# A change to a kernel

A Trainium2 kernel in raw Bass. Each change is traced through the code before it is run; then its result is given, and at the end why.

## The inputs

The reference program's inputs, by name, type and shape:

~~~text
L0_attn_hidden_states: float32 [2, 1024, 256]
L0_attn_Wq: float32 [256, 256]
L0_attn_Wk: float32 [256, 256]
L0_attn_Wv: float32 [256, 256]
L0_attn_Wo: float32 [256, 256]
L0_attn_splat_positions: float32 [16, 8, 16]
L0_attn_splat_directions: float32 [16, 8, 16]
L0_attn_splat_log_scales: float32 [16, 8]
L0_attn_splat_log_amplitudes: float32 [16, 8]
L0_attn_directional_strength: float32 []
L0_attn_position_sensitivity: float32 []
L0_attn_gsa_strength: float32 []
L0_ffn_gate_w: float32 [256, 768]
L0_ffn_up_w: float32 [256, 768]
L0_ffn_down_w: float32 [768, 256]
L0_ffn_gate_scale: float32 [768]
L0_ffn_up_scale: float32 [768]
L0_ffn_down_scale: float32 [256]
L1_attn_memory: float32 [256, 128]
L1_attn_Wq: float32 [1024, 256]
L1_attn_Wk: float32 [1024, 128]
L1_attn_Wv: float32 [1024, 128]
L1_attn_Wo: float32 [256, 1024]
L1_attn_log_beta: float32 [8]
L1_attn_g_state: float32 [256]
L1_attn_b_state: float32 [256]
L1_attn_g_mem: float32 [128]
L1_attn_b_mem: float32 [128]
L1_ffn_ln1_w: float32 [256]
L1_ffn_ln2_w: float32 [256]
L1_ffn_kv_d_w: float32 [256, 64]
L1_ffn_q_d_w: float32 [256, 64]
L1_ffn_k_u_w: float32 [64, 128]
L1_ffn_v_u_w: float32 [64, 256]
L1_ffn_q_u_w: float32 [64, 128]
L1_ffn_rope_k_w: float32 [256, 128]
L1_ffn_rope_q_w: float32 [64, 128]
L1_ffn_o_w: float32 [256, 256]
L1_ffn_sh_gate: float32 [256, 128]
L1_ffn_sh_up: float32 [256, 128]
L1_ffn_sh_down: float32 [128, 256]
L1_ffn_r_gate: float32 [7, 256, 128]
L1_ffn_r_up: float32 [7, 256, 128]
L1_ffn_r_down: float32 [7, 128, 256]
L1_ffn_router_w: float32 [256, 7]
L1_ffn_router_b: float32 [7]
~~~

## The kernel

This version passes the check below. Parts that the changes do not touch are left out, as marked.

~~~python
from collections import deque
from contextlib import ExitStack, contextmanager
from itertools import islice
import numpy as np
import concourse.bass as bass
from concourse import mybir
F32 = mybir.dt.float32
F32R = mybir.dt.float32r
BF16 = mybir.dt.bfloat16
U32 = mybir.dt.uint32
ALU = mybir.AluOpType
ACT = mybir.ActivationFunctionType
X_AXIS = mybir.AxisListType.X
P = 128
B, S, D = 2, 1024, 256
T = B * S
NT = T // P
DC = D // P
# ... lines 19 to 33 left out
class Kernel:
    def __init__(self, nc, ctx, ins, out):
        self.nc, self.ctx, self.ins, self.out = nc, ctx, ins, out
# ... lines 37 to 52 left out
    def sems(self, names):
        return [self.sem(n) for n in names.split()]
    def sb(self, name, shape, dt=F32):
        self.n += 1
        return self.scopes[-1].enter_context(self.nc.sbuf_tensor(f"{name}_{self.n}", shape, dt))
# ... lines 58 to 73 left out
class Stage:
# ... lines 75 to 83 left out
    def sp(self, e):
        pass
# ... lines 86 to 153 left out
class FirstNorm(Stage):
# ... lines 155 to 160 left out
            self.xn = [k.sb("xn", [P, D]) for _ in range(2)]
            self.pt = [k.ps("pt", [P, DC, P]) for _ in range(2)]
# ... lines 163 to 167 left out
    def sp(self, e):
        k = self.k
        e.dma_start(k.x[:, 0:NT // 2], k.ins["x_a"]).then_inc(self.x_loaded, 16)
        e.dma_start(k.x[:, NT // 2:], k.ins["x_b"]).then_inc(self.x_loaded, 16)
        e.dma_start(self.wv[:], k.ins["wv0"]).then_inc(self.wv_loaded, 16)
        for n, (tile, name) in enumerate(zip(self.rounding.raw, ("gate_w", "up_w", "down_w"))):
            e.dma_start(tile[:], k.ins[name]).then_inc(self.rounding.loaded, 16)
            if n == 0:
                for weight, source in self.rest.weights():
                    e.dma_start(weight[:], k.ins[source]).then_inc(self.rest.loaded, 16)
        w = self.rounding
        for tile, name in ((w.gs, "gate_s"), (w.us, "up_s"), (w.dsc, "down_s")):
            e.dma_start(tile[:], k.ins[name]).then_inc(w.scales_loaded, 16)
# ... lines 181 to 242 left out
class QueriesAndKeys(Stage):
# ... lines 244 to 270 left out
    def sp(self, e):
        k = self.k
        for n in range(self.ROUNDS):
            i, s = n // 2, n % 2
            scratch, cols = (k.rec_q, k.rec_k)[s], slice((i % 2) * 512, (i % 2) * 512 + 512)
            for c in range(DC):
                e.wait_ge(self.lo_made, 2 * n + c + 1)
                for r, t in ((0, self.hi), (HD, self.lo)):
                    h0 = (i // 2) * H + c * 8
                    e.dma_start(scratch[h0:h0 + 8, r:r + HD, cols], f32(t[s][c][:])).then_inc(self.sent[2 * s + c], 16)
            e.wait_ge(self.f_steps, 6 * (n + 1))
            for r in range(4):
                h0 = (i // 2) * H
                e.dma_start(scratch[h0:h0 + H, 2 * HD + r * NS:2 * HD + (r + 1) * NS, cols],
                            f32(self.fs[s][r][:])).then_inc(self.f_sent[s], 16)
# ... lines 286 to 429 left out
        self.gs, self.us, self.dsc = k.sb("gs", [P, FC]), k.sb("us", [P, FC]), k.sb("dsc", [P, D])
        self.loaded, self.scales_loaded, self.steps = k.sems("loaded scales_loaded steps")
# ... lines 432 to 468 left out
class SwiGLU(Stage):
# ... lines 470 to 479 left out
            self.py = [k.ps("py", [P, D]) for _ in range(2)]
# ... lines 481 to 485 left out
        self.gate_in, self.up_in, self.silu_made, self.fused, self.fh_made, self.fl_made, self.down_in, self.scaled, self.added = k.sems(
            "gate_in up_in silu_made fused fh_made fl_made down_in scaled added")
# ... lines 488 to 521 left out
    def sp(self, e):
        self.first.send(e)
# ... lines 524 to 584 left out
class Together(Stage):
# ... lines 586 to 599 left out
    def sp(self, e):
        for part in self.parts:
            part.sp(e)
# ... lines 603 to 605 left out
class AttentionOperands:
    def __init__(self, k, kinds, scope, early):
# ... lines 608 to 617 left out
        self.loaded = [k.sem("loaded") for _ in range(3)]
# ... lines 619 to 629 left out
    def load(self, k, e, g):
        p = g % 3
        for w, (_, tile, at, first) in enumerate(self.of):
            u, q, keys = self.head(g, w), self.qs[p][:, tile, :], self.ks[p][:, tile, :]
            for t, r, src, n in ((q, 0, k.rec_q, 32), (q, 32, k.rec_q, 16), (keys, 0, k.rec_k, 16), (keys, 16, k.rec_k, 32)):
                e.dma_start(f32(t[at + r:at + r + n, :]), src[u, first:first + n, :]).then_inc(self.loaded[p], 16)
class AttentionStart(Stage):
# ... lines 637 to 645 left out
    def sp(self, e):
        t = self.t
        self.records.wait_stored(e)
        for p in range(t.early):
            e.wait_ge(self.made, 2 * (p + 1))
            t.load(self.k, e, p)
# ... lines 652 to 684 left out
class FirstMaxima:
    def __init__(self, k):
# ... lines 687 to 689 left out
        self.x_in, self.x_read, self.steps, self.whole, self.sent = k.sems("x_in x_read steps whole sent")
        self.px = None
    def product(self, e, n):
        if n:
            e.wait_ge(self.x_read, n)
        else:
            e.wait_ge(self.ops.loaded[0], 16 * self.ops.PARTS)
# ... lines 697 to 704 left out
    def row(self, e):
# ... lines 706 to 709 left out
        e.tensor_tensor(most[:, 0, 3::-2, :], most[:, 0, 3::-2, :], most[:, 0, 0:3:2, :],
                        ALU.subtract).then_inc(self.whole, 1)
# ... lines 712 to 730 left out
class Attention(Stage):
# ... lines 732 to 734 left out
    def __init__(self, k, operands, t, records, begun=None):
        self.k, self.ops, self.t, self.records = k, operands, t, records
        self.begun, self.before = begun, 0 if begun is None else 1
        self.order = self.ORDERS[operands.nk]
        self.vals, self.heads = k.vals, k.heads
        (self.x_in, self.x_read, self.max_whole, self.max_steps, self.row_sent, self.scored, self.exp_made, self.cut,
         self.summed, self.po_read, self.rec_steps, self.head_out) = k.sems(
            "x_in x_read max_whole max_steps row_sent scored exp_made cut summed po_read rec_steps head_out")
        self.place_made = k.sem("place_made")
        self.loaded = operands.loaded
# ... lines 745 to 765 left out
    def schedule(self):
        groups, n = self.ops.groups, len(self.blocks)
        if self.begun is None:
# ... lines 769 to 771 left out
        for g in range(groups):
            ahead = self.maxima(g + 1) if g + 1 < groups else iter(())
# ... lines 774 to 777 left out
            for what in self.order if g else self.first():
# ... lines 779 to 781 left out
                elif what == "m":
                    yield from islice(ahead, 1)
# ... lines 784 to 821 left out
    def sp(self, e):
        k, tl, t = self.k, self.ops, self.t
        for what, g, _, _ in self.units:
            if what == "load":
                if g < 3:
                    e.wait_ge(self.place_made, 2 * (g + 1 - tl.early))
                else:
                    e.wait_ge(self.scored, 48 * (g - 2))
                if g == tl.groups // B:
                    self.records.wait_stored(e)
                tl.load(k, e, g)
# ... lines 833 to 838 stand in the diff
            e.wait_ge(self.begun.sent, 16)
        e.wait_ge(self.row_sent, 16 * (tl.groups - self.before))
    def places(self, g, what, arg):
        at = self.units.index((what, g, None, arg))
        return sum(u[0] in ("max", "rows", "turn") for u in self.units[:at + 1])
    def pe(self, e):
        k, tl, ops = self.k, self.t, self.ops
        places, scores, maxed, std_place = 0, 0, -1, {}
        for what, g, w, arg in self.units:
# ... lines 848 to 851 left out
            if what == "max":
                if g > maxed:
                    e.wait_ge(self.loaded[p], 16 * ops.PARTS * (g // 3 + 1))
# ... lines 855 to 868 left out
            elif what == "scores":
# ... lines 870 to 873 left out
                if scores % 48 == 0:
                    if g or self.begun is None:
                        e.wait_ge(self.row_sent, 16 * (g + 1 - self.before))
                    else:
                        e.wait_ge(self.begun.sent, 16)
# ... lines 879 to 881 left out
                e.matmul(tl.pss[scores % 3][:, 512 - width:512], ops.ks[p][at:at + STACK + 1, tile, j * P:(j + 1) * P],
                         ops.qs[p][at:at + STACK + 1, tile, q1 - width:q1], start=fresh, stop=True,
                         skip_group_check=not fresh).then_inc(self.scored, 1)
# ... lines 885 to 906 left out
    def act(self, e):
        tl, n = self.t, len(self.blocks)
        scores = 0
        for what, g, w, arg in self.units:
            if what == "scores":
                width, _ = self.width(arg)
                e.wait_ge(self.scored, scores + 1)
# ... lines 914 to 923 left out
    def dve(self, e):
        tl = self.t
        places, turns, rec, most_steps = 0, 0, Steps(self.rec_steps), Steps(self.max_steps)
        for what, g, w, arg in self.units:
# ... lines 928 to 933 left out
            elif what == "rows":
# ... lines 935 to 937 left out
                if self.ops.nk == 2:
                    most_steps(least)
                    e.wait_ge(self.max_steps, most_steps.n)
                    e.tensor_tensor(most[:, 0, 3::-2, :], most[:, 0, 3::-2, :], most[:, 0, 0:3:2, :],
                                    ALU.subtract).then_inc(self.max_whole, 1)
# ... lines 943 to 990 left out
class OutputAndMemory(Stage):
    def __init__(self, k):
# ... lines 993 to 999 stand in the diff
            self.wq, self.wo = (k.sb(n, [P, HH, D]) for n in ("wq", "wo"))
            self.wk, self.wv = (k.sb(n, [P, HH, P]) for n in ("wk", "wv"))
# ... lines 1002 to 1005 left out
            self.pk, self.pv = k.ps("pk", [P, NM]), k.ps("pv", [P, NM])
            self.pa = [[k.ps("pa", [P, 2, D]) for _ in range(3)]]
# ... lines 1008 to 1026 stand in the diff
            e.wait_ge(self.o_made, t + 1)
            if t >= 3:
                e.wait_ge(self.added, t - 2)
            for c in range(DC):
                x = e.transpose(self.py[t % 3][:, 0, c * P:(c + 1) * P], self.o[t % 4][:, c * P:(c + 1) * P], k.ident[:])
            x.then_inc(self.turned, 1)
        def keys(h):
            if h:
                e.wait_ge(self.kt_made, h)
# ... lines 1036 to 1042 stand in the diff
                turn(t + 1)
            e.wait_ge(self.ot_made, t + 1)
            products(e, self.py[t % 3][:, 1], [(self.ot[t % 4][:, c, :], self.w[:, c, :])
                                               for c in range(DC)]).then_inc(self.y_in, 1)
        e.wait_ge(self.mem_normed, MC)
# ... lines 1048 to 1050 left out
        e.wait_ge(self.loaded, 128)
        e.wait_ge(self.mt_made, 1)
        e.wait_ge(self.added, NT)
# ... lines 1054 to 1068 left out
    def act(self, e):
        k = self.k
        for t in range(NT):
            if t == 12:
                e.wait_ge(self.mem_var, 1)
                half_root(k, e, self.mm.var).then_inc(self.mem_root, 1)
                e.wait_ge(self.loaded, 128)
                e.activation(self.beta[:], self.beta[:], ACT.Exp).then_inc(self.beta_made, 1)
            e.wait_ge(self.turned, t + 1)
            if t >= 4:
                e.wait_ge(self.y_in, t - 3)
            e.activation(self.ot[t % 4][:], self.py[t % 3][:, 0].rearrange("p (c q) -> p c q", c=DC),
                         ACT.Copy).then_inc(self.ot_made, 1)
        e.wait_ge(self.beta_halved, 1)
# ... lines 1083 to 1098 left out
        half_root(k, e, k.hop_scale).then_inc(self.h_roots, 1)
        half_root(k, e, k.rms).then_inc(self.h_roots, 1)
    def dve(self, e):
        k = self.k
        mem, of_x, of_h = Steps(self.mem_steps), Steps(self.x_steps), Steps(self.h_steps)
        for t in range(NT):
            if t == 8:
                e.wait_ge(self.loaded, 128)
                self.mm.start(e, self.mem, mem, range(MC))
                self.mm.finish(e, mem, self.mem_var)
            if t == 14:
                e.wait_ge(self.mem_root, 1)
                mem(e.reciprocal(self.mm.var[:], self.mm.var[:]))
                e.wait_ge(self.beta_made, 1)
                e.tensor_scalar(self.beta[:], self.beta[:], 0.5, None, ALU.mult).then_inc(self.beta_halved, 1)
                e.wait_ge(self.mem_steps, mem.n)
                for m in range(MC):
                    e.tensor_scalar(self.mn[:, m, :], self.mem[:, m, :], self.mm.mean[:, m:m + 1], self.mm.var[:, m:m + 1],
                                    ALU.subtract, ALU.mult).then_inc(self.mem_normed, 1)
            e.wait_ge(self.y_in, t + 1)
            e.tensor_tensor(k.x[:, t, :], k.x[:, t, :], self.py[t % 3][:, 1], ALU.add).then_inc(self.added, 1)
            if t:
                e.wait_ge(self.added, t)
# ... lines 1122 to 1124 left out
        e.wait_ge(self.added, NT)
# ... lines 1126 to 1137 left out
        for h in range(HH):
            for t in (2 * h, 2 * h + 1):
                e.tensor_scalar(k.h[:, t, :], k.x[:, t, :], self.mx.mean[:, t:t + 1], self.mx.var[:, t:t + 1],
                                ALU.subtract, ALU.mult).then_inc(self.h_made, 1)
# ... lines 1142 to 1149 left out
        of_h(e.tensor_copy(k.hop_mean[:], mean[:]))
        of_h(e.tensor_tensor(mean[:], mean[:], mean[:], ALU.mult))
        of_h(e.tensor_copy(k.hop_scale[:], var[:]))
        e.wait_ge(self.h_steps, of_h.n)
        e.tensor_tensor(k.rms[:], mean[:], var[:], ALU.add).then_inc(self.h_squares, 1)
        for n, root in enumerate((k.hop_scale, k.rms)):
            e.wait_ge(self.h_roots, n + 1)
            of_h(e.reciprocal(root[:], root[:]))
    def pool(self, e):
        for t in range(NT):
            if t >= 4:
                e.wait_ge(self.turned, t - 3)
            e.tensor_copy(self.o[t % 4][:].rearrange("p (h d) -> p h d", h=H),
                          self.heads[:, t // QT * H:(t // QT + 1) * H, t % QT, :]).then_inc(self.o_made, 1)
class Hopfield(Stage):
# ... lines 1165 to 1173 left out
                 26: [(22, 0), (22, 1)], 27: [(23, 0)]}
    def __init__(self, k):
        self.k = k
# ... lines 1177 to 1183 stand in the diff
            self.sw = [k.sb("sw", [P, 2, HH, NM]) for _ in range(self.CHAINS + 1)]
            self.ra, self.rp = [k.sb("ra", [P, NM, 2]) for _ in range(7)], [k.sb("rp", [P, NM, 2]) for _ in range(6)]
            self.top = [k.sb("top", [P, 16, 8]) for _ in chains]
# ... lines 1187 to 1190 left out
            self.tau = [k.sb("tau", [P, 16]) for _ in range(3)]
            self.m2, self.root, self.rec = ([k.sb(n, [P, w, 16]) for w in (1, 2)] for n in "m2 root rec".split())
            self.inv, self.w, self.y = (k.sb(n, [P, 2, 16]) for n in "inv w y".split())
# ... lines 1194 to 1203 stand in the diff
            "least_made first_made joint_made first_asked joint_asked first_root joint_root move_made next_move_made")
        self.summed, self.spread_made, self.pool_steps = k.sems("summed spread_made pool_steps")
    def tile(self, g, i):
        return 2 * (g % 4 + 4 * (g // 12)) + i
# ... lines 1208 to 1211 left out
    def wait_negated(self, e, g, r):
        if r == 0:
            e.wait_ge(self.least_made, g + 1)
        elif r == 1:
            e.wait_ge(self.first_made, g + 1)
# ... lines 1217 to 1233 left out
        return [[] for _ in range(self.PAIRS + 1)]
    def view(self, g, q):
# ... lines 1236 to 1245 stand in the diff
        def turn(g, q):
            n = 8 * g + q
            e.wait_ge(self.cut_made, n + 1)
            if n >= 2:
                e.wait_ge(self.wt_made, n - 1)
            if q < 2 and self.begins(g + 4):
                e.wait_ge(self.xt_made, self.tile(g + 4, q) + 1)
            for h in range(2):
                for c in range(2):
                    x = e.transpose(self.pt[n % 2][:, 2 * h + c, :], self.view(g, q)[:, h, c * P:(c + 1) * P], k.ident[:])
            x.then_inc(self.turned, 1)
        def scores(g, i, half):
            n, step = 4 * g + 2 * i + half, g // 4 % 3
            if n >= 2:
                e.wait_ge(self.s_made, n - 1)
            if step:
                e.wait_ge(self.wt_made, 8 * (g - 4) + 4 * i + 2 * half + 2)
            else:
                e.wait_ge(self.xt_made, 2 * (g % 4 + 4 * (g // 12)) + i + 1)
            rhs = k.again if step else k.to_scores
            for h in range(4):
                for c in range(2):
                    lhsT = self.turned_view(g - 4, i, 4 * half + h, c) if step else self.xt[g % 4][:, i, c, :]
                    x = e.matmul(self.pss[n % 2][:, h, :], lhsT, rhs[:, 4 * half + h, c, :], start=c == 0, stop=c == 1)
            x.then_inc(self.scored, 1)
        def result(g, i, h):
# ... lines 1272 to 1277 left out
                             start=(h, c) == (0, 0), stop=(h, c) == (HH - 1, 1))
            if h == HH - 1:
# ... lines 1280 to 1286 stand in the diff
                e.wait_ge(self.wt_made, 8 * (g - 4))
            for c in range(DC):
                x = e.transpose(self.pt[i][:, c, :], self.xn[n % 2][:, c * P:(c + 1) * P], k.ident[:])
            x.then_inc(self.state_in, 1)
        for i in range(2):
            state(0, i)
        for beat in range(-1, self.n + 3):
            results, q = self.results(beat), 0
            for what in self.PE_ORDER:
# ... lines 1296 to 1304 left out
                elif what == "x":
                    if self.begins(beat + 2):
                        for i in range(2):
                            state(beat + 2, i)
                elif beat + 1 < self.n:
                    scores(beat + 1, *divmod("abcd".index(what), 2))
    def act(self, e):
        e.drain()
        ra = 0
        def relus(g, r, q, n):
            self.wait_negated(e, g, r)
            if n >= 7:
                e.wait_ge(self.ra_read, n - 6)
# ... lines 1318 to 1320 left out
            x.then_inc(self.ra_made, 1)
# ... lines 1322 to 1328 left out
        def square(g, q):
            n = 8 * g + q
            e.wait_ge(self.turned, n + 1)
            e.activation(self.view(g, q).rearrange("p h n -> p (h n)"), self.pt[n % 2][:].rearrange("p a t -> p (a t)"),
                         ACT.Square).then_inc(self.wt_made, 1)
        def scores(g, i, half):
            n = 4 * g + 2 * i + half
            e.wait_ge(self.scored, n + 1)
            if self.ends(g - 5):
                e.wait_ge(self.y_in, self.tile(g - 5, i) + 1)
            e.activation(self.sw[g % 5][:, i, 4 * half:4 * half + 4, :], self.pss[n % 2][:], ACT.Copy).then_inc(self.s_made, 1)
        def cut(g, q):
# ... lines 1341 to 1344 left out
            x.then_inc(self.cut_made, 1)
# ... lines 1346 to 1372 left out
    def pool(self, e):
        e.drain()
        k = self.k
        e.memset(self.carry[:], 1.0).then_inc(self.consts, 1)
        for n in range(8):
            e.memset(self.share[:, n:n + 1], -1.0 / (n + 1)).then_inc(self.consts, 1)
            e.memset(self.spread[:, n:n + 1], (n + 1) ** -0.5).then_inc(self.consts, 1)
        e.wait_ge(self.consts, 17)
        e.memset(self.carry[:].rearrange("p (h n) -> p h n", n=8)[:, :, 0], 0.0).then_inc(self.consts, 1)
        rp, taus = 0, 0
        def state(g):
            for i in range(2):
                n = self.tile(g, i)
                if n >= 2:
                    e.wait_ge(self.state_in, n - 1)
                e.tensor_scalar(self.xn[n % 2][:], k.h[:, n, :], k.hop_mean[:, n:n + 1], k.hop_scale[:, n:n + 1],
                                ALU.subtract, ALU.mult).then_inc(self.xn_made, 1)
        def most(g, r):
            nonlocal rp, taus
            self.wait_negated(e, g, r)
            e.tensor_scalar(self.tau[r][:], self.negated(g, r), -1.0, 0.0, ALU.mult, ALU.add).then_inc(self.tau_made, 1)
# ... lines 1394 to 1398 left out
            e.wait_ge(self.tau_made, taus)
            for q in range(self.BY_ACT, self.PAIRS):
                if rp >= 6:
                    e.wait_ge(self.rp_read, rp - 5)
# ... lines 1403 to 1405 left out
                x.then_inc(self.rp_made, 1)
                rp += 1
        def spread(g):
            e.wait_ge(self.summed, g + 1)
            e.tensor_tensor(self.sums[:], self.sums[:], self.share[:].unsqueeze(1).to_broadcast([P, 16, 8]),
                            ALU.mult).then_inc(self.pool_steps, 1)
# ... lines 1412 to 1418 stand in the diff
                most(rounds[2], 2)
            if 1 <= beat <= self.n:
                spread(beat - 1)
            if 1 in rounds:
                most(rounds[1], 1)
            if self.begins(beat + 1):
                state(beat + 1)
            if 0 in rounds:
                most(rounds[0], 0)
    def start(self, e, g):
        e.wait_ge(self.top_made, 16 * (g + 1))
# ... lines 1430 to 1435 left out
    def first_step(self, e, g, step, read_a, read_p):
# ... lines 1437 to 1441 left out
        e.wait_ge(self.ra_read, read_a)
        e.wait_ge(self.rp_read, read_p)
# ... lines 1444 to 1455 left out
        at = step(e.tensor_tensor(root, z, root, ALU.subtract))
# ... lines 1457 to 1461 left out
        e.scalar_tensor_tensor(self.neg[then][:, 1], move, -1.0 / NM, neg, ALU.mult, ALU.add).then_inc(self.first_made, 1)
    def joint_step(self, e, beat, step, read_a, read_p):
# ... lines 1464 to 1472 left out
        e.wait_ge(self.ra_read, read_a)
        e.wait_ge(self.rp_read, read_p)
# ... lines 1475 to 1489 left out
        at = step(e.tensor_tensor(y, z_old, z, ALU.subtract))
# ... lines 1491 to 1520 left out
        e.scalar_tensor_tensor(new_neg, new_move, -1.0 / NM, neg, ALU.mult, ALU.add).then_inc(self.joint_made, 1)
    def dve(self, e):
        e.drain()
# ... lines 1524 to 1530 stand in the diff
                pass
        def moments(g, r, between):
            st = self.st[(g + 1 + r) % 2][:, r]
            pool, act = range(self.BY_ACT, self.PAIRS), range(self.BY_ACT)
            for q in [*pool, *act] if r != 1 else [*act, *pool]:
                if q < self.BY_ACT:
                    e.wait_ge(self.ra_made, self.bn_a + 1)
                    e.bn_stats(st[:, q, :], self.ra[self.bn_a % 7][:].rearrange("p n h -> p (n h)")).then_inc(self.ra_read, 1)
                    self.bn_a += 1
                else:
                    e.wait_ge(self.rp_made, self.bn_p + 1)
                    e.bn_stats(st[:, q, :], self.rp[self.bn_p % 6][:].rearrange("p n h -> p (n h)")).then_inc(self.rp_read, 1)
# ... lines 1543 to 1546 left out
        def largest(g, i, half, between):
            n = 4 * g + 2 * i + half
            e.wait_ge(self.s_made, n + 1)
            for h in range(4 * half, 4 * half + 4):
                e.max(self.top[g % 4][:, 8 * i + h, :], self.sw[g % 5][:, i, h, :]).then_inc(self.top_made, 1)
                next(between, None)
        def state(g, i):
            n = self.tile(g, i)
            e.wait_ge(self.state_in, n + 1)
# ... lines 1556 to 1563 stand in the diff
            e.wait_ge(self.y_in, n + 1)
            e.tensor_tensor(k.x[:, n, :], k.x[:, n, :], self.pz[i][:], ALU.add).then_inc(self.y_out, 1)
        for i in range(2):
            state(0, i)
        late = iter(())
        for beat in self.beats():
# ... lines 1570 to 1583 left out
            if w is not None:
                largest(w, 0, 0, joint)
            if self.begins(beat + 1):
                for i in range(2):
                    state(beat + 1, i)
            if w is not None:
# ... lines 1590 to 1596 left out
            if w is not None:
# ... lines 1598 to 1601 left out
class LatentProjections(Stage):
    PARTS = ((0, 0), (1, 0), (0, 1), (1, 1))
    stores_go_on = True
    def __init__(self, k, operands, place):
# ... lines 1606 to 1610 left out
        with k.scope():
# ... lines 1612 to 1615 left out
            self.xn = [k.sb("xn", [P, D]) for _ in range(8)]
# ... lines 1617 to 1619 left out
            self.pt = [k.ps("pt", [P, DC, P]) for _ in range(2)]
# ... lines 1621 to 1623 left out
        (self.ln_loaded, self.wd_loaded, self.w_loaded, self.rope_loaded, self.hi_made, self.lo_made, self.xn_by_dve,
         self.xn_by_act, self.turned, self.xh_made, self.xl_made, self.vals_clear, self.cleared, self.down, self.dh_made,
         self.dl_made, self.a_in, self.b_in, self.ta_made, self.tb_made, self.summed, self.th_made, self.tl_made,
         self.v_in, self.v_out) = k.sems(
            "ln_loaded wd_loaded w_loaded rope_loaded hi_made lo_made xn_by_dve xn_by_act turned xh_made xl_made vals_clear "
# ... lines 1629 to 1632 left out
    def sp(self, e):
        k, ops = self.k, self.operands
        e.dma_start(self.ln1[:], k.ins["ln1_w"]).then_inc(self.ln_loaded, 16)
        for n, src, _ in self.names:
            e.dma_start(self.raw[n][:], k.ins[src]).then_inc(self.wd_loaded if n == "wd" else self.w_loaded, 16)
        for tile, src in ((self.cos, "rope_cos"), (self.sin, "rope_sin")):
            e.dma_start(tile[:], k.ins[src][:, 0:S]).then_inc(self.rope_loaded, 16)
        for i in range(NB):
            for n, (s, c) in enumerate(self.PARTS):
                scratch, h0 = (k.rec_q, k.rec_k)[s], (i // 2) * H + c * 8
                e.wait_ge(self.tl_made, 4 * i + n + 1)
                for r, t in ((0, self.th), (HD, self.tl)):
                    e.dma_start(scratch[h0:h0 + 8, r:r + HD, (i % 2) * 512:(i % 2) * 512 + 512],
                                f32(t[n])).then_inc(self.sent[n], 16)
            if i == 1:
                for n in range(4):
                    e.wait_ge(self.sent[n], 64)
                e.wait_ge(self.cleared, 2)
                ops.load(k, e, 0)
        for g in range(1, ops.early):
            e.wait_ge(self.cleared, 2 * (g + 1))
            ops.load(k, e, g)
# ... lines 1655 to 1657 left out
    def pe(self, e):
        k, hi, lo = self.k, self.hi, self.lo
        def turn(t):
# ... lines 1661 to 1668 left out
            x.then_inc(self.turned, 1)
# ... lines 1670 to 1722 left out
    def act(self, e):
        k = self.k
        def high(t):
            i, ts = t // 4, slice(t % 4 * P, (t % 4 + 1) * P)
            e.wait_ge(self.turned, t + 1)
# ... lines 1728 to 1732 left out
        def norm(t):
            if t >= 8:
                e.wait_ge(self.turned, t - 7)
            e.activation(self.xn[t % 8][:], k.h[:, t, :], ACT.Copy, scale=k.rms[:, t:t + 1]).then_inc(self.xn_by_act, 1)
# ... lines 1737 to 1760 left out
        e.wait_ge(self.w_loaded, 16 * (len(self.names) - 1))
# ... lines 1762 to 1787 left out
    def dve(self, e):
        k = self.k
        def low(t):
            i, ts = t // 4, slice(t % 4 * P, (t % 4 + 1) * P)
            e.wait_ge(self.xh_made, DC * (t + 1))
            for c in range(DC):
                e.scalar_tensor_tensor(self.xl[i % 2][:, c, ts], self.pt[t % 2][:, c, :], self.ln1[:, c:c + 1],
                                       f32(self.xh[i % 2][:, c, ts]), ALU.mult, ALU.subtract).then_inc(self.xl_made, 1)
        def latents(i):
            e.wait_ge(self.dh_made, i + 1)
            e.tensor_tensor(self.dl[i % 2][:], self.pd[:], f32(self.dh[i % 2][:]), ALU.subtract).then_inc(self.dl_made, 1)
        def turned(i, n):
# ... lines 1800 to 1807 left out
        def rest(i, n):
            m = 4 * i + n
            e.wait_ge(self.th_made, m + 1)
            e.scalar_tensor_tensor(self.tl[n], self.ta[m % 2][:], 1.0 if self.PARTS[n][0] else HD ** -0.5,
                                   f32(self.th[n]), ALU.mult, ALU.subtract).then_inc(self.tl_made, 1)
        for t in range(4):
            e.tensor_scalar(self.xn[t][:], k.h[:, t, :], k.rms[:, t:t + 1], None, ALU.mult).then_inc(self.xn_by_dve, 1)
# ... lines 1815 to 1817 left out
        for m, (n, _, _) in enumerate(self.names):
            e.wait_ge(self.hi_made, m + 1)
            e.tensor_tensor(self.lo[n][:], self.raw[n][:], f32(self.hi[n][:]), ALU.subtract).then_inc(self.lo_made, 1)
# ... lines 1821 to 1860 left out
class OutputAndExperts(Stage):
    TURN, LOGITS = 9, 11
    def __init__(self, k):
# ... lines 1864 to 1866 left out
        with k.scope():
# ... lines 1868 to 1874 left out
            self.xn = [k.sb("xn", [P, D]) for _ in range(8)]
# ... lines 1876 to 1883 left out
            with k.scope():
# ... lines 1885 to 1887 left out
                self.pt = [k.ps("pt", [P, DC, P]) for _ in range(2)]
# ... lines 1889 to 1891 left out
            self.py = [k.ps("py", [P, D]) for _ in range(4)]
        (self.wo_loaded, self.small_loaded, self.loaded, self.dw_loaded, self.o_made, self.o_turned, self.ot_made,
         self.o_in, self.added, self.stats, self.var_made, self.squares, self.root_made, self.rms_made, self.xn_made,
         self.turned, self.xh_made, self.xl_made, self.xs_made, self.logits_in, self.logits_out, self.hi_made,
         self.lo_made, self.steps, self.sig_made, self.gate_in, self.up_in, self.silu_made, self.fused, self.h_added,
         self.y_in, self.y_read, self.dh_made, self.dl_made, self.zh_made, self.zl_made, self.shared) = k.sems(
            "wo_loaded small_loaded loaded dw_loaded o_made o_turned ot_made o_in added stats var_made squares root_made "
            "rms_made xn_made turned xh_made xl_made xs_made logits_in logits_out hi_made lo_made steps sig_made gate_in "
            "up_in silu_made fused h_added y_in y_read dh_made dl_made zh_made zl_made shared")
    def sp(self, e):
        k = self.k
        e.dma_start(self.wo[:], k.ins["lat_o"]).then_inc(self.wo_loaded, 16)
        for tile, name in ((self.ln2, "ln2_w"), (self.rb, "router_b"), (self.rw, "router_w")):
            e.dma_start(tile[:], k.ins[name]).then_inc(self.small_loaded, 16)
        for tile, name in ((self.g, "moe_gate"), (self.u, "moe_up")):
            e.dma_start(tile[:], k.ins[name]).then_inc(self.loaded, 16)
        e.dma_start(self.dw[:], k.ins["moe_down"]).then_inc(self.dw_loaded, 16)
    def steps_before(self):
        return range(NT + self.LOGITS)
    def pe(self, e):
        k = self.k
        def turn(t):
            e.wait_ge(self.o_made, t + 1)
            if t >= 4:
                e.wait_ge(self.added, t - 3)
# ... lines 1917 to 1923 stand in the diff
            t = u
            if t + 2 < NT:
# ... lines 1926 to 1931 stand in the diff
            if 0 <= t < NT:
                e.wait_ge(self.xn_made, t + 1)
                if t >= 2:
                    e.wait_ge(self.xl_made, DC * (t - 1))
                for c in range(DC):
                    x = e.transpose(self.pt[t % 2][:, c, :], self.xn[t % 8][:, c * P:(c + 1) * P], k.ident[:])
                x.then_inc(self.turned, 1)
# ... lines 1939 to 1947 left out
        e.wait_ge(self.added, NT)
        e.wait_ge(self.xl_made, DC * NT)
        e.wait_ge(self.logits_out, NT)
        def down(m):
# ... lines 1952 to 1956 left out
            for t in range(4):
# ... lines 1958 to 1960 left out
                products(e, self.py[t][:], [(zh[:, ts], self.dh[:, n, :]), (zh[:, ts], self.dl[:, n, :]),
                                            (zl[:, ts], self.dh[:, n, :])]).then_inc(self.y_in, 1)
# ... lines 1963 to 1979 left out
    def act(self, e):
        k = self.k
        for u in self.steps_before():
            t = u
            if t < NT:
# ... lines 1985 to 1987 left out
                e.activation(self.ot[t % 4][:], self.po[t % 4][:, 0].rearrange("p (c q) -> p c q", c=DC),
                             ACT.Copy).then_inc(self.ot_made, 1)
# ... lines 1990 to 1993 left out
            if 0 <= b < NT // 4 and u % 4 == 3:
                e.wait_ge(self.rms_made, b + 1)
                for t in range(4 * b, 4 * b + 4):
                    if t >= 8:
                        e.wait_ge(self.turned, t - 7)
                    e.activation(self.xn[t % 8][:], k.h[:, t, :], ACT.Copy, scale=k.rms[:, t:t + 1]).then_inc(self.xn_made, 1)
            t = u - self.TURN
            if 0 <= t < NT:
                if t == 0:
                    e.wait_ge(self.small_loaded, 48)
                e.wait_ge(self.turned, t + 1)
                for c in range(DC):
                    e.activation(self.xh[:, c, t * P:(t + 1) * P], self.pt[t % 2][:, c, :], ACT.Copy,
                                 scale=self.ln2[:, c:c + 1]).then_inc(self.xh_made, 1)
            if u == 5 or u == 8:
                e.wait_ge(self.loaded, 32)
# ... lines 2010 to 2016 left out
        for m in range(NB * NE):
# ... lines 2018 to 2023 left out
            if m >= 3:
                e.wait_ge(self.y_in, 4 * (m - 2))
# ... lines 2026 to 2059 left out
    def dve(self, e):
# ... lines 2061 to 2066 left out
        for u in self.steps_before():
            t = u
            if t < NT:
                e.wait_ge(self.o_in, t + 1)
                e.tensor_tensor(k.h[:, t, :], k.h[:, t, :], self.po[t % 4][:, 1], ALU.add).then_inc(self.added, 1)
            t = u - 1
            if 0 <= t < NT:
                e.wait_ge(self.added, t + 1)
# ... lines 2075 to 2086 left out
            if 0 <= t < NT:
                e.wait_ge(self.xh_made, DC * (t + 1))
                for c in range(DC):
                    e.scalar_tensor_tensor(self.xl[:, c, t * P:(t + 1) * P], self.pt[t % 2][:, c, :], self.ln2[:, c:c + 1],
                                           f32(self.xh[:, c, t * P:(t + 1) * P]), ALU.mult,
                                           ALU.subtract).then_inc(self.xl_made, 1)
# ... lines 2093 to 2099 left out
        def down(m):
            i, n = m // NE, m % NE
            for t in range(4):
                u = 4 * i + t
                col = self.wts[:, u, n - 1:n] if n else self.total[:, u:u + 1]
                e.wait_ge(self.y_in, 4 * m + t + 1)
# ... lines 2106 to 2131 left out
    def pool(self, e):
        k = self.k
        for t in range(NT):
            e.tensor_copy(self.o[t][:].rearrange("p (h d) -> p h d", h=H),
                          self.heads[:, t // QT * H:(t // QT + 1) * H, t % QT, :]).then_inc(self.o_made, 1)
        for m, (lo, raw, hi) in enumerate(((self.gl, self.g, self.gh), (self.ul, self.u, self.uh))):
            e.wait_ge(self.hi_made, m + 1)
            for n in range(NE):
                w = slice(n * P, (n + 1) * P)
                e.tensor_tensor(lo[:, :, w], raw[:, :, w], f32(hi[:, :, w]), ALU.subtract).then_inc(self.lo_made, 1)
# ... lines 2142 to 2147 left out
        def low(m):
            e.wait_ge(self.zh_made, m + 1)
            if m >= 3:
                e.wait_ge(self.y_in, 4 * (m - 2))
            e.tensor_tensor(self.zl[m % 3][:], self.hz[m % 3][:], f32(self.zh[m % 3][:]), ALU.subtract).then_inc(self.zl_made, 1)
        def add(t):
            e.tensor_tensor(k.x[:, t, :], k.x[:, t, :], k.h[:, t, :], ALU.add).then_inc(self.h_added, 1)
        def low_down(n):
            e.tensor_tensor(self.dl[:, n, :], self.dw[:, n, :], f32(self.dh[:, n, :]), ALU.subtract).then_inc(self.dl_made, 1)
# ... lines 2157 to 2159 left out
        e.wait_ge(self.added, NT)
# ... lines 2161 to 2174 left out
class Store(Stage):
    def __init__(self, k):
        self.k, self.stored = k, k.sem("stored")
    def sp(self, e):
# ... lines 2179 to 2188 stand in the diff
    k.hop_mean, k.hop_scale, k.rms = k.sb("hop_mean", [P, NT]), k.sb("hop_scale", [P, NT]), k.sb("rms", [P, NT])
    out = [Constants(k)]
    with ExitStack() as kept:
        with k.scope():
            k.blend = k.sb("blend", [P, 4, 4])
            opening = FirstMaxima(k)
            with ExitStack() as held:
                with k.scope():
# ... lines 2197 to 2201 left out
                        out += [FirstNorm(k, rest, weights), rest]
                    operands = AttentionOperands(k, ["std", "gsa"], held, 2)
                    opening.ops = operands
# ... lines 2205 to 2210 stand in the diff
            k.again, k.to_out = (k.sb_right(kept, n, [P, HH, 2, NM], F32) for n in ("again", "to_out"))
            through = k.used()
            last = OutputAndMemory(k)
# ... lines 2214 to 2228 left out
def two_layer_kernel(nc, ins, out):
    with ExitStack() as ctx:
        k = Kernel(nc, ctx, ins, out)
# ... lines 2232 to 2253 left out
        def sync(e):
            for n, stage in enumerate(todo):
                if stage.stores_go_on:
                    e.sem_inc(k.stage_end, 1)
                stage.sp(e)
# ... lines 2259 to 2266 left out
def layout(a):
# ... lines 2268 to 2278 left out
    o["wv0"], o["wo0"] = rows(f["L0_attn_Wv"].T), rows(f["L0_attn_Wo"].T)
    pos, dirs = f["L0_attn_splat_positions"], f["L0_attn_splat_directions"]
    for name, t in (("splat_pos", pos), ("splat_dir", dirs), ("neg_half", None)):
        m = np.zeros((D, H * NS), np.float32)
        for h in range(H):
            m[h * HD:(h + 1) * HD, h * NS:(h + 1) * NS] = -0.5 if t is None else t[h].T
# ... lines 2285 to 2333 left out
def kernel(**inputs):
# ... lines 2335 to 2338 left out
    ins = {n: nc.dram_tensor("in_" + n, a.shape, mybir.dt.from_np(a.dtype), kind="ExternalInput").ap()
# ... lines 2340 to 2344 left out
~~~

## The check

Each version is built for the chip and then run in the instruction-level simulator with its race detector on. The run must end, and the outputs must be finite and agree with the reference within bounds. A version can fail by a data race, a semaphore race, a deadlock, NaN or inf, wrong values, a read of memory that it has not written, or a refusal by the build. The simulator fills memory that was never written with NaN and refuses most reads of bytes that still belong to an earlier tile.

## Change 1, to the kernel above

~~~diff
--- before.py
+++ after.py
@@ -833,6 +833,8 @@
             elif what == "rows":
                 e.wait_ge(self.x_read, self.places(g, "rows", None))
                 e.dma_start(rows_of(tl, g), f32(t.rows[g % 2][:])).then_inc(self.row_sent, 16)
+        if self.begun is not None:
+            e.dma_start(k.ahead[:], k.ins["wo0"]).then_inc(k.ahead_loaded, 16)
         for p in range(3):
             e.wait_ge(self.loaded[p], 16 * tl.PARTS * len(range(p, tl.groups, 3)))
         if self.begun is not None:
@@ -993,7 +995,7 @@
         self.k = k
         self.heads = k.heads
         with k.scope():
-            self.w = k.sb("w", [P, DC, D])
+            self.w = k.ahead
             self.o = [k.sb("o", [P, D]) for _ in range(4)]
             self.ot = [k.sb("ot", [P, DC, P]) for _ in range(4)]
             self.mem = k.sb("mem", [P, MC, P])
@@ -1008,19 +1010,21 @@
             with k.scope():
                 self.py = [k.ps("py", [P, 2, D]) for _ in range(3)]
             self.pa.append([k.ps("pa", [P, 2, D]) for _ in range(3)])
-        (self.w_loaded, self.loaded, self.o_made, self.turned, self.ot_made, self.y_in, self.added, self.mem_steps,
+        (self.loaded, self.o_made, self.turned, self.ot_made, self.y_in, self.added, self.mem_steps,
          self.mem_var, self.mem_root, self.beta_made, self.beta_halved, self.mem_normed, self.mem_turned, self.mt_made,
          self.k_in, self.kt_made, self.vt_made, self.folded, self.a_out, self.c_out, self.x_steps, self.x_var,
          self.x_root, self.h_made, self.h_steps, self.h_squares, self.h_roots) = k.sems(
-            "w_loaded loaded o_made turned ot_made y_in added mem_steps mem_var mem_root beta_made beta_halved mem_normed "
+            "loaded o_made turned ot_made y_in added mem_steps mem_var mem_root beta_made beta_halved mem_normed "
             "mem_turned mt_made k_in kt_made vt_made folded a_out c_out x_steps x_var x_root h_made h_steps h_squares "
             "h_roots")
     def sp(self, e):
-        e.dma_start(self.w[:], self.k.ins["wo0"]).then_inc(self.w_loaded, 16)
         for tile, name in ((self.mem, "memory"), (self.gm, "g_mem"), (self.bm, "b_mem"), (self.beta, "log_beta"),
                            (self.wk, "hop_k"), (self.wv, "hop_v"), (self.wq, "hop_q"), (self.wo, "hop_o")):
             e.dma_start(tile[:], self.k.ins[name]).then_inc(self.loaded, 16)
+        e.dma_start(self.k.gs[:], self.k.ins["g_state"]).then_inc(self.k.state_loaded, 16)
+        e.dma_start(self.k.bs[:], self.k.ins["b_state"]).then_inc(self.k.state_loaded, 16)
         e.wait_ge(self.loaded, 128)
+        e.wait_ge(self.k.state_loaded, 32)
     def pe(self, e):
         k = self.k
         def turn(t):
@@ -1036,7 +1040,7 @@
                 e.wait_ge(self.vt_made, h)
             e.matmul(self.pk[:], self.wk[:, h, :], self.mt[:], start=True, stop=True)
             e.matmul(self.pv[:], self.wv[:, h, :], self.mt[:], start=True, stop=True).then_inc(self.k_in, 1)
-        e.wait_ge(self.w_loaded, 16)
+        e.wait_ge(k.ahead_loaded, 16)
         turn(0)
         for t in range(NT):
             if t + 1 < NT:
@@ -1177,7 +1181,6 @@
         self.n = self.CHAINS * self.GROUPS * self.STEPS
         chains = range(self.CHAINS)
         with k.scope():
-            self.gs, self.bs = k.sb("gs", [P, DC]), k.sb("bs", [P, DC])
             self.carry, self.share, self.spread = k.sb("carry", [P, 128]), k.sb("share", [P, 8]), k.sb("spread", [P, 8])
             self.xn = [k.sb("xn", [P, D]) for _ in range(2)]
             self.xt = [k.sb("xt", [P, 2, DC, P]) for _ in chains]
@@ -1194,10 +1197,10 @@
             self.pss = [k.ps("pss", [P, 4, NM]) for _ in range(2)]
             self.pt = [k.ps("pt", [P, 4, P]) for _ in range(2)]
             self.pz = [k.ps("pz", [P, D]) for _ in range(2)]
-        (self.loaded, self.consts, self.tau_made, self.xn_made, self.state_in, self.xt_made, self.scored, self.s_made, self.top_made,
+        (self.first_made, self.consts, self.tau_made, self.xn_made, self.state_in, self.xt_made, self.scored, self.s_made, self.top_made,
          self.ra_made, self.rp_made, self.ra_read, self.rp_read, self.cut_made, self.turned, self.wt_made,
          self.y_in, self.y_out, self.math) = k.sems(
-            "loaded consts tau_made xn_made state_in xt_made scored s_made top_made ra_made rp_made ra_read rp_read cut_made "
+            "first_made consts tau_made xn_made state_in xt_made scored s_made top_made ra_made rp_made ra_read rp_read cut_made "
             "turned wt_made y_in y_out math")
         (self.least_made, self.first_made, self.joint_made, self.first_asked, self.joint_asked, self.first_root,
          self.joint_root, self.move_made, self.next_move_made) = k.sems(
@@ -1236,10 +1239,6 @@
         return self.sw[g % 5][:, q // 4, 2 * (q % 4):2 * (q % 4) + 2, :]
     def turned_view(self, g, i, h, c):
         return self.sw[g % 5][:, i, h, c * P:(c + 1) * P]
-    def sp(self, e):
-        e.dma_start(self.gs[:], self.k.ins["g_state"]).then_inc(self.loaded, 16)
-        e.dma_start(self.bs[:], self.k.ins["b_state"]).then_inc(self.loaded, 16)
-        e.wait_ge(self.loaded, 32)
     def pe(self, e):
         e.drain()
         k = self.k
@@ -1280,7 +1279,10 @@
                 x.then_inc(self.y_in, 1)
         def state(g, i):
             n = self.tile(g, i)
-            e.wait_ge(self.xn_made, n + 1)
+            if n < 2:
+                e.wait_ge(self.first_made, n + 1)
+            else:
+                e.wait_ge(self.xn_made, n - 1)
             if n >= 2:
                 e.wait_ge(self.xt_made, n - 1)
             if g >= 4:
@@ -1412,7 +1414,6 @@
             e.wait_ge(self.pool_steps, g + 1)
             e.tensor_tensor(self.sums[:], self.sums[:], self.spread[:].unsqueeze(1).to_broadcast([P, 16, 8]),
                             ALU.add).then_inc(self.spread_made, 1)
-        state(0)
         for beat in self.beats():
             rounds = {r: g for g, r in self.rounds(beat)}
             if 2 in rounds:
@@ -1524,7 +1525,11 @@
         k = self.k
         step = Steps(self.math)
         self.bn_a, self.bn_p = 0, 0
-        e.wait_ge(self.loaded, 32)
+        for i in range(2):
+            n = self.tile(0, i)
+            e.tensor_scalar(self.xn[n % 2][:], k.h[:, n, :], k.hop_mean[:, n:n + 1], k.hop_scale[:, n:n + 1],
+                            ALU.subtract, ALU.mult).then_inc(self.first_made, 1)
+        e.wait_ge(k.state_loaded, 32)
         e.wait_ge(self.consts, 18)
         def finish(ops):
             for _ in ops:
@@ -1556,8 +1561,8 @@
             if g >= 12:
                 e.wait_ge(self.scored, 4 * (g - 11))
             for c in range(DC):
-                x = e.tensor_scalar(self.xt[g % 4][:, i, c, :], self.pt[i][:, c, :], self.gs[:, c:c + 1],
-                                    self.bs[:, c:c + 1], ALU.mult, ALU.add)
+                x = e.tensor_scalar(self.xt[g % 4][:, i, c, :], self.pt[i][:, c, :], k.gs[:, c:c + 1],
+                                    k.bs[:, c:c + 1], ALU.mult, ALU.add)
             x.then_inc(self.xt_made, 1)
         def result(g, i):
             n = self.tile(g, i)
@@ -1917,7 +1922,6 @@
             for c in range(DC):
                 x = e.transpose(self.po[t % 4][:, 0, c * P:(c + 1) * P], self.o[t][:, c * P:(c + 1) * P], k.ident[:])
             x.then_inc(self.o_turned, 1)
-        e.wait_ge(self.wo_loaded, 16)
         turn(0)
         turn(1)
         for u in self.steps_before():
@@ -1926,6 +1930,8 @@
                 turn(t + 2)
             if t < NT:
                 e.wait_ge(self.ot_made, t + 1)
+                if t == 0:
+                    e.wait_ge(self.wo_loaded, 16)
                 products(e, self.po[t % 4][:, 1], [(self.ot[t % 4][:, c, :], self.wo[:, c, :])
                                                    for c in range(DC)]).then_inc(self.o_in, 1)
             t = u - self.TURN
@@ -2179,10 +2185,12 @@
         e.dma_start(self.k.out, self.k.x[:]).then_inc(self.stored, 16)
         e.wait_ge(self.stored, 16)
 def stages(k):
+    k.ahead_loaded, k.state_loaded = k.sems("ahead_loaded state_loaded")
     first = k.used()
     k.rec_q = k.nc.dram_tensor("rec_q", [B * H, REC, S], F32, kind="Internal").ap()
     k.rec_k = k.nc.dram_tensor("rec_k", [B * H, REC, S], F32, kind="Internal").ap()
     k.x = k.sb("x", [P, NT, D])
+    k.gs, k.bs = k.sb("gs", [P, DC]), k.sb("bs", [P, DC])
     k.vals = k.sb("vals", [P, NT, H, 32])
     place = k.vals[:].rearrange("p t h d -> p (t h d)")
     k.h, half = place[:, 0:NT * D].rearrange("p (t d) -> p t d", t=NT), place[:, NT * D:]
@@ -2205,6 +2213,7 @@
                     start = AttentionStart(k, operands, rest)
                     out.append(Together(start, SwiGLU(k, weights, start, opening)))
                 k.heads = k.sb("heads", [P, B * H, QT, HD])
+                k.ahead = k.sb("ahead", [P, DC, D])
                 with k.scope():
                     out.append(Attention(k, operands, AttentionTiles(k, operands), rest, opening))
             k.to_scores = half.rearrange("p (h m n) -> p h m n", h=HH, m=2)
~~~

### Trace

1. Hunks in order.
- Attention.sp: a `wo0` DMA into `k.ahead`, +16 on `k.ahead_loaded`, after the unit loop.
- OutputAndMemory: `self.w` becomes `k.ahead`; `w_loaded` goes; sp loads `k.gs` and `k.bs` (`state_loaded`, 32); PE waits on `ahead_loaded`.
- Hopfield: local `gs`, `bs`, `loaded` and sp go; a name `first_made` enters the first `k.sems` tuple; PE `state` splits its wait at n = 2; pool's `state(0)` goes; DVE makes the first two `xn` tiles.
- OutputAndExperts: the `wo_loaded` wait moves behind the first turns.
- `stages`: two semaphores, `k.gs`/`k.bs`, and `k.ahead` [128, 2, 256].

2. Lifetime of `k.ahead`. It is made beside `k.heads`, outside the inner `with k.scope()` holding Attention, so it goes on `scopes[-1]`, the scope around the body that also builds `last = OutputAndMemory(k)`. It survives as `k.heads` does. It costs 2048 B per partition during Attention, and `w` of equal size disappears later. The full total is not printed. The shape [P, DC, D] matches the old `w`, so the DMA source fits.

3. Is the early DMA safe over bytes of the SwiGLU stage? It is issued on the sync queue after every load and rows unit. Those waited on `place_made`, `scored` and `x_read` of Attention itself. The stage boundary lines are left out, but this DMA comes later on the queue than accesses already depending on Attention's work. AttentionTiles is constructed after `k.ahead` and cannot share its bytes.

4. Completion of that load. Attention.sp does not wait for it, but PE has `e.wait_ge(k.ahead_loaded, 16)` before `turn(0)` and the first `products` using `self.w`. One DMA feeds that semaphore, and the full 16 means landed, as the Trainium skill's DMA page says. `opening` is passed as `begun`, so the guarded line is issued. Closed by the PE wait.

5. `k.gs` and `k.bs`. Two DMAs add 32; OutputAndMemory.sp waits 32 and Hopfield DVE waits `k.state_loaded` 32 before any `state(g, i)`. Their total is awaited, not a partial count. They are allocated beside `k.x`, so no scope frees them. `self.gs` in the SwiGLU weights is another attribute on another object. Sound.

6. `wo_loaded`. PE `turn` reads `self.o[t]` and `k.ident`, not `self.wo`. The first read of `self.wo` is `products` at t = 0, directly behind the moved wait. Nothing is lost.

7. Pool's removed `state(0)`. It used to make tiles 0 and 1, two increments of `xn_made`. Now the first pool increment belongs to tile 2. PE for n = 2 waits `xn_made >= 1`, n = 3 waits 2, n = 15 waits 14. `tile(g, i)` gives 0..7 for g = 0..3 and 8..15 for g = 12..15, so 14 pool tiles match. Pool's rewrite of `xn[0]` for n = 2 waits `state_in >= 1`, raised by the PE transpose of tile 0, which itself waited for DVE. The slots are ordered.

8. DVE's new operands. `e.drain()` leads `dve`; `k.h`, `hop_mean` and `hop_scale` are SBUF and were written by DVE in OutputAndMemory, so the drain covers that engine's writes. `tensor_scalar` with two [P, 1] fp32 scalars is the form pool used. PE at n = 0 waits `first_made >= 1`, at n = 1 waits 2. Which semaphore is that name bound to?

9. The first tuple assigns `self.first_made` from its string. The next statement is `(self.least_made, self.first_made, self.joint_made, ...) = k.sems("least_made first_made joint_made ...")`. It rebinds the same attribute. The semaphore from the first tuple is therefore orphaned, and `self.first_made` everywhere means the one raised at the end of `first_step`: `e.scalar_tensor_tensor(self.neg[then][:, 1], ...).then_inc(self.first_made, 1)`. Methods run after construction, so the DVE prologue raises this one as well.

10. Does sharing break the PE? Its waits for 1 and 2 come from the prologue, first in DVE program order, before any `first_step`. PE starts correctly. Every increment is by DVE in order, so the count has one incrementing sequence, which argues against a semaphore race as the first label.

11. The other readers: `wait_negated` has `elif r == 1: e.wait_ge(self.first_made, g + 1)`. For g = 0 the threshold is 1. Before the change only the end of `first_step` for group 0 could reach 1. Now the first prologue `tensor_scalar` reaches it. For g = 1 the threshold 2 is met by the prologue too. For g = 5 the threshold 6 is met once four first steps, groups 0..3, are done; the step that writes group 5's vector would be the eighth increment. Every round-1 wait runs two groups early to the last group, though never too late, so there is no hang here.

12. What the early wait exposes. ACT's `relus(g, 1, q, n)` and pool's `most(g, 1)` use `negated(g, 1)`; pool reads it in `e.tensor_scalar(self.tau[r][:], self.negated(g, r), -1.0, 0.0, ...)`. The body of `negated` is left out, but the guard and the `neg[then][:, 1]` write pair them. Could another wait order them? `rp_read`, `ra_read` concern the relu slots and are raised by `bn_stats`, which for group g round 0 precedes `first_step`, not its end. `first_asked`/`first_root` is a handshake in the middle of the step, before the final `scalar_tensor_tensor`. Pool's `spread` waits on `summed`, whose place in the DVE order is left out; on pool it may order some group, but ACT shows no such wait. No printed line restores the edge for ACT.

13. Consequence: ACT and pool read round-1 thresholds while DVE still has to write them, an SBUF read against a DVE write with no semaphore between. For the first groups the bytes may be unwritten, giving NaN, and for later ones stale. Both follow from the same missing order.

14. Weighing. The loads, lifetimes and counts of the other hunks close. The certain fault is the double binding of `first_made`, loosening the round-1 wait by two. With the race detector on, the unordered read and write of `neg` should be named first; an unwritten read or NaN is the nearest alternative, wrong values behind it. Forecast: a data race in Hopfield.

Verdict before the run: it fails with a data race (chance of passing: 3 in 100).

### Result

The version read memory that it had not written, or went out of bounds.

~~~text
RuntimeError: Attempt to read data for sbuf tensor neg_344 (id: 212) accessed memory that's potentially conflicting with
  - f2_73 (line 57, 
~~~

## Trying a fix

Step 9 found the double binding; steps 11 and 12 give the early reads. The message names `neg_344`, read while its bytes still belong to `f2_73`, so no write of `neg` came first. The text is cut after `line 57`. The prologue needs a semaphore name of its own.

~~~diff
--- before.py
+++ after.py
@@ -1198,8 +1198,8 @@
             self.pt = [k.ps("pt", [P, 4, P]) for _ in range(2)]
             self.pz = [k.ps("pz", [P, D]) for _ in range(2)]
-        (self.first_made, self.consts, self.tau_made, self.xn_made, self.state_in, self.xt_made, self.scored, self.s_made, self.top_made,
+        (self.xn_begun, self.consts, self.tau_made, self.xn_made, self.state_in, self.xt_made, self.scored, self.s_made, self.top_made,
          self.ra_made, self.rp_made, self.ra_read, self.rp_read, self.cut_made, self.turned, self.wt_made,
          self.y_in, self.y_out, self.math) = k.sems(
-            "first_made consts tau_made xn_made state_in xt_made scored s_made top_made ra_made rp_made ra_read rp_read cut_made "
+            "xn_begun consts tau_made xn_made state_in xt_made scored s_made top_made ra_made rp_made ra_read rp_read cut_made "
             "turned wt_made y_in y_out math")
         (self.least_made, self.first_made, self.joint_made, self.first_asked, self.joint_asked, self.first_root,
@@ -1281,5 +1281,5 @@
             n = self.tile(g, i)
             if n < 2:
-                e.wait_ge(self.first_made, n + 1)
+                e.wait_ge(self.xn_begun, n + 1)
             else:
                 e.wait_ge(self.xn_made, n - 1)
@@ -1529,5 +1529,5 @@
             n = self.tile(0, i)
             e.tensor_scalar(self.xn[n % 2][:], k.h[:, n, :], k.hop_mean[:, n:n + 1], k.hop_scale[:, n:n + 1],
-                            ALU.subtract, ALU.mult).then_inc(self.first_made, 1)
+                            ALU.subtract, ALU.mult).then_inc(self.xn_begun, 1)
         e.wait_ge(k.state_loaded, 32)
         e.wait_ge(self.consts, 18)
~~~

The PE waits for 1 and 2 meet the two prologue writes of `xn`, and `first_made` again counts only first steps, so `wait_negated` holds each round-1 reader until its vector is written. The semaphore total stays as it was, since the first tuple already made one that was orphaned. A fault in the moved loads or in the lifetime of `k.ahead` could still show, but the waits printed for them close. Chance of passing: 88 in 100.

The patched version passed the check.

The run confirms that the four edited lines close the fault, though no edit was tested alone; the patched version was not run on a chip. It cures: `first_made` again counts first steps alone, with no wait added. It gives up nothing, since DVE still makes the first two `xn` tiles and the early loads stay. The printed lines show no second name bound this way.

## Why change 1 failed

A second assignment to an attribute replaces the first, by Python's rule, and `wait_ge` compares a total without asking which instruction raised it. Before the change `first_step` alone raised `first_made`, so `g + 1` meant that group `g`'s vector was written. The body of `negated` is left out; that it reads `neg` rests on its name, the guard and the tile that the message names.

A chip would be harmed as well: the Trainium skill's "Trainium Architecture — The Big Picture" says that engines synchronize only through semaphores, so the reader could take stale bytes as thresholds.

The trace in hindsight. Steps 9 to 12 reach the cause, and the recount in step 11 holds: two prologue increments plus four first steps give 6, and group 5's own step would be the eighth increment.

Step 14 went wrong in the label: "the unordered read and write of `neg` should be named first". It put the race detector ahead of the memory check without ordering the events. For group 0 no earlier write of that round-1 vector stands in the printed lines. The check "refuses most reads of bytes that still belong to an earlier tile", and such a refusal can come at the read itself, before DVE has issued the write that would race with it.

Step 13 had "the bytes may be unwritten" and drew NaN from it. The NaN fill is in memory that nothing ever wrote, whereas these bytes had been another tile's. Asking for group 0 who last owned the bytes would have put the refusal ahead of both the data race and NaN.

To carry over. When a change adds a semaphore name to one unpacked tuple, look for the same attribute in every other assignment on that object and recount every wait on it. If the loosened wait guards a tile's first write, the refusal of an unwritten or foreign read can come before any race report.
